# A change to a kernel

A Trainium2 kernel in raw Bass. Each change is traced through the code before it is run; then its result is given, and at the end why.

## The inputs

From the reference program:

~~~python
kernel_name = 'mk_flamingo_gated_d1_seqx_r8_3b777a'
~~~

The reference program's inputs, by name, type and shape:

~~~text
x: float32 [4, 256, 128]
ctx_2048: float32 [4, 256, 256]
mask_BxS2_fk1: float32 [4, 256]
g_xattn: float32 [1]
g_ffn: float32 [1]
L0_xattn_W_src: float32 [256, 256]
L0_xattn_b_src: float32 [256]
L0_xattn_W_tgt: float32 [128, 128]
L0_xattn_b_tgt: float32 [128]
L0_xattn_W_out: float32 [128, 256]
L0_xattn_b_out: float32 [128]
L0_ffn_router_w: float32 [128, 8]
L0_ffn_router_b: float32 [8]
L0_ffn_w1: float32 [8, 128, 1024]
L0_ffn_b1: float32 [8, 1024]
L0_ffn_w2: float32 [8, 512, 128]
L0_ffn_b2: float32 [8, 128]
~~~

## The kernel

This version passes the check below.

~~~python
import concourse.bass as bass
from concourse import mybir
from contextlib import ExitStack
B, S, D, F = 4, 256, 128, 256
H, HD = 8, 16
HP = 32
G, HG = 2, 4
P = 128
N = B * S
NT = N // P
E, HID = 8, 512
ROUTED = NT + E - 1
HC = HID // P
PAY = D + 1
EPS = 1e-5
MASKED = -2.0 ** 100
NOWHERE = 4 * N
A_ID, A_WK, A_BQK, A_MASK, A_GATES, A_END = 0, 128, 640, 644, 652, 654
B_WQ, B_RW, B_RB, B_TRI, B_THR, B_PRI, B_ROW, B_TILE, B_TROW = 0, 256, 264, 272, 400, 464, 472, 488, 608
B_END = 623
WARM_UP = 58
VPAD_SET, QBD_SET, FILL_SET = 5, 6, 8
C_WV, C_WOX, C_WOA, C_BV, C_BO, C_END = 0, 256, 384, 512, 640, 768
assert B_TROW + ROUTED == B_END
def build(nc, x, ctxT, mask_row, key_mask, query_mask, pack_a, pack_b, pack_c, w1, b1, w2, b2, out):
    f32, f32r, bf16, i32 = mybir.dt.float32, mybir.dt.float32r, mybir.dt.bfloat16, mybir.dt.int32
    ALU, ACT, AX = mybir.AluOpType, mybir.ActivationFunctionType, mybir.AxisListType
    ds = bass.ds
    slots = nc.dram_tensor("slots", (E * N + P, PAY), f32).ap()
    x1_dram = nc.dram_tensor("x1_dram", (N, D), f32).ap()
    with ExitStack() as ctx:
        def sb(name, shape, dt=f32):
            return ctx.enter_context(nc.sbuf_tensor(name, shape, dt))
        def sem(name):
            return ctx.enter_context(nc.semaphore(name))
        a_sb = sb("a_sb", [P, A_END])
        ident = a_sb[:, A_ID:A_ID + P]
        b_sb = sb("b_sb", [P, B_END])
        wq_sb = b_sb[:, B_WQ:B_WQ + G * P]
        rw_sb, rb_sb = b_sb[:, B_RW:B_RW + E], b_sb[:, B_RB:B_RB + E]
        c_sb = sb("c_sb", [P, C_END])
        wv_sb = c_sb[:, C_WV:C_WV + 2 * D].rearrange("p (f d) -> p f d", f=2)
        wox_sb, woa_sb = c_sb[:, C_WOX:C_WOX + D], c_sb[:, C_WOA:C_WOA + D]
        bv_sb, bo_sb = c_sb[:, C_BV:C_BV + D], c_sb[:, C_BO:C_BO + D]
        maskcol_sb = sb("maskcol_sb", [P, NT])
        tg = sb("tg", [P, 2])
        warm = sb("warm", [1, 2])
        w1_sb = sb("w1_sb", [P, E * 2 * HID])
        w2_sb = sb("w2_sb", [P, E * HC * D])
        b2_sb = sb("b2_sb", [P, E * D])
        tri_bf = sb("tri_bf", [P, P], bf16)
        ones_bf = sb("ones_bf", [P, P], bf16)
        ones_f = sb("ones_f", [P, E])
        stats = sb("stats", [P, NT, 6])
        mv = sb("mv", [P, NT, 2])
        veps = sb("veps", [P, NT])
        rstd = sb("rstd", [P, NT])
        stats2 = sb("stats2", [P, NT, 6])
        mv2 = sb("mv2", [P, NT, 2])
        veps2 = sb("veps2", [P, NT])
        rstd2 = sb("rstd2", [P, NT])
        half_neg = sb("half_neg", [P, NT])
        xnT = sb("xnT", [P, N])
        k1 = sb("k1", [P, G, N])
        q1 = sb("q1", [P, G, N])
        k1r = sb("k1r", [P, G, N], f32r)
        q1r = sb("q1r", [P, G, N], f32r)
        vpad = sb("vpad", [P, NT, H, HP])
        negmax = sb("negmax", [P, 2, G, 2, P])
        q2 = sb("q2", [P, 2, G, S])
        x1 = sb("x1", [P, NT, D])
        qbd = sb("qbd", [P, 2, G, HG, S])
        probs = sb("probs", [P, G, 2, HG, S])
        o_sb = sb("o_sb", [P, G * S])
        rec = sb("rec", [P, 4, HG])
        attn = sb("attn", [P, 2, G, HG * HD])
        attnT = sb("attnT", [P, S])
        bot = sb("bot", [P, D])
        pay = sb("pay", [P, NT, PAY])
        xn2T = sb("xn2T", [P, S])
        xb = sb("xb", [P, NT, D])
        early = sb("early", [P, E * 2 * HID])
        b1_sb = early
        taken = [0]
        def carve(*shape):
            n = 1
            for d in shape:
                n *= d
            v = early[:, taken[0]:taken[0] + n]
            taken[0] += n
            return v.rearrange("p (a b) -> p a b", a=shape[0]) if len(shape) == 2 else v
        ctx_sb, maskkq, xn, x_sb = carve(2, N), carve(2, N), carve(NT, D), carve(NT, D)
        bmv = carve(NT, D)
        wk_sb = a_sb[:, A_WK:A_WK + 2 * G * P].rearrange("p (f o) -> p f o", f=2)
        bqk_sb = a_sb[:, A_BQK:A_BQK + 2 * G].rearrange("p (s g) -> p s g", s=2)
        assert taken[0] <= E * 2 * HID
        mask4, masked4 = [probs[0:HG, g, 0, :, :].rearrange("p j t -> p (j t)") for g in range(2)]
        gsb, asb = k1[:, 0, :].rearrange("p (a b) -> p a b", a=2), k1[:, 1, :].rearrange("p (a b) -> p a b", a=2)
        sg, u = q1[:, 0, :].rearrange("p (a b) -> p a b", a=2), q1[:, 1, :].rearrange("p (a b) -> p a b", a=2)
        gT = xb[:, :, :].rearrange("p t d -> p (t d)").rearrange("p (a b) -> p a b", a=2)
        lg = sb("lg", [P, 2, E])
        lmax = sb("lmax", [P, 2])
        hit = sb("hit", [P, 2, E])
        key = sb("key", [P, 2, E])
        kmax = sb("kmax", [P, 2])
        onehot = sb("onehot", [P, NT, E], bf16)
        before = sb("before", [P, NT + 1, E], bf16)
        over = sb("over", [P, E, E])
        ntile = sb("ntile", [P, E])
        ends = sb("ends", [P, E])
        place = sb("place", [P, 2, E])
        placed = sb("placed", [P, 2, E])
        posf = sb("posf", [P, 2])
        pos = sb("pos", [P, NT], i32)
        past = sb("past", [P, ROUTED, E])
        npast = sb("npast", [P, ROUTED])
        expert = sb("expert", [P, ROUTED], i32)
        skip = sb("skip", [P, E])
        skipped = sb("skipped", [P, ROUTED, E])
        rowsum = sb("rowsum", [P, ROUTED])
        rowplus = sb("rowplus", [P, ROUTED])
        first_row = sb("first_row", [P, ROUTED], i32)
        fill = sb("fill", [P, PAY])
        xs = sb("xs", [P, 2, PAY])
        ids = sb("ids", [P, ROUTED], i32)
        x1g = sb("x1g", [P, 2, D])
        xT = sb("xT", [P, 2, P])
        yb = sb("yb", [P, 2, D])
        res = sb("res", [P, 2, D])
        bank = [ctx.enter_context(nc.psum_tensor(f"bank{i}", [P, 512], f32)) for i in range(8)]
        x_in, mask_in, a_in, b_in, c_in = map(sem, "x_in mask_in a_in b_in c_in".split())
        w1_in, w2_in, b1_in = map(sem, "w1_in w2_in b1_in".split())
        pool_set, chain, bot_rdy, achain = map(sem, "pool_set dve_step bot_rdy act_step".split())
        masked_rdy, var_rdy, rstd_rdy, xn_rdy = map(sem, "masked_rdy var_rdy rstd_rdy xn_rdy".split())
        ctx_in, kmask_in, qmask_in, masked_in = [[sem(f"{name}{half}") for half in range(2)] for name in
                                                 "ctx_in kmask_in qmask_in masked_in".split()]
        xnT_ps, xnT_rdy, kq_ps, kq_rdy, kqr_rdy, v_ps, v_rdy, bmv_rdy, tg_rdy, xb_rdy = map(
            sem, "xnT_ps xnT_rdy kq_ps kq_rdy kqr_rdy v_ps v_rdy bmv_rdy tg_rdy xb_rdy".split())
        s1_ps, max_rdy, mt_ps, q2_rdy, qbd_rdy, s2_ps, exp_rdy, av_ps, o_rdy = map(
            sem, "s1_ps max_rdy mt_ps q2_rdy qbd_rdy s2_ps exp_rdy av_ps o_rdy".split())
        sum_ps, attn_rdy, proj_ps, var2_rdy, rstd2_rdy, xn2_rdy, xn2T_ps, xn2T_rdy, lg_ps, lg_rdy, hot_rdy = map(
            sem, "sum_ps attn_rdy proj_ps var2_rdy rstd2_rdy xn2_rdy xn2T_ps xn2T_rdy lg_ps lg_rdy hot_rdy".split())
        rank_ps, pos_rdy, expert_rdy, row_rdy, filled, id_rdy, sent, b2t_rdy, x1_rdy, x1_out, maskcol_rdy, col_rdy = map(
            sem, "rank_ps pos_rdy expert_rdy row_rdy filled id_rdy sent b2t_rdy x1_rdy x1_out maskcol_rdy col_rdy".split())
        oT_ps, norm_rdy, aT_ps = map(sem, "oT_ps norm_rdy aT_ps".split())
        ids_rdy, yb_rdy, x1g_clear = map(sem, "ids_rdy yb_rdy x1g_clear".split())
        x1g_in = [sem("x1g_in0"), sem("x1g_in1")]
        xs_in = [sem("xs_in0"), sem("xs_in1")]
        out_done = [sem("out_done0"), sem("out_done1")]
        xT_ps, xT_rdy, hg_ps, ha_ps, g_rdy, a_rdy, sg_rdy, u_rdy, gT_ps, gT_rdy, y_ps, fin_rdy = map(
            sem, "xT_ps xT_rdy hg_ps ha_ps g_rdy a_rdy sg_rdy u_rdy gT_ps gT_rdy y_ps fin_rdy".split())
        block = ctx.enter_context(nc.Block())
        STEPS = range(-2, ROUTED + 1)
        def is_tile(i):
            return 0 <= i < ROUTED
        def columns(half):
            return slice(half * 512, half * 512 + 512)
        @block.sync
        def _(sp):
            def load_context(half):
                sp.dma_start(ctx_sb[:, :, columns(half)],
                             ctxT.rearrange("(f p) t -> p f t", p=P)[:, :, columns(half)]).then_inc(ctx_in[half], 16)
            sp.dma_start(x_sb, x.rearrange("(t p) d -> p t d", p=P)).then_inc(x_in, 16)
            load_context(0)
            sp.wait_ge(kmask_in[0], 16)
            sp.dma_start(b_sb[:, :], pack_b).then_inc(b_in, 16)
            sp.dma_start(maskkq[:, 1, columns(0)], query_mask[:, columns(0)]).then_inc(qmask_in[0], 16)
            sp.dma_start(c_sb[:, :], pack_c).then_inc(c_in, 16)
            load_context(1)
            sp.dma_start(maskkq[:, 1, columns(1)], query_mask[:, columns(1)]).then_inc(qmask_in[1], 16)
            sp.wait_ge(masked_in[1], 16)
            sp.dma_start(w1_sb[:, :].rearrange("p (e f) -> p e f", e=E), w1.rearrange("e p f -> p e f")).then_inc(w1_in, 16)
            sp.dma_start(w2_sb[:, :].rearrange("p (e c d) -> p e c d", e=E, c=HC),
                         w2.rearrange("e (c p) d -> p e c d", p=P)).then_inc(w2_in, 16)
            sp.wait_ge(v_rdy, NT)
            sp.wait_ge(kq_rdy, 8)
            sp.wait_ge(xb_rdy, 1)
            sp.dma_start(b1_sb[:, :], b1.rearrange("e f -> (e f)").partition_broadcast(P)).then_inc(b1_in, 16)
            sp.dma_start(b2_sb[:, :], b2.rearrange("e f -> (e f)").partition_broadcast(P)).then_inc(b1_in, 16)
            for b in range(B):
                sp.wait_ge(x1_rdy, b + 1)
                sp.dma_start(x1_dram[b * S:(b + 1) * S, :].rearrange("(t p) d -> p t d", p=P),
                             x1[:, 2 * b:2 * b + 2, :]).then_inc(x1_out, 16)
            sp.wait_ge(row_rdy, 1)
            sp.wait_ge(sent, 16 * NT)
            def load(i):
                r = sp.value_load(first_row[0:1, ds(i, 1)], min_val=0, max_val=E * N)
                if i >= 2:
                    sp.wait_ge(xT_ps, i - 1)
                    sp.wait_ge(ids_rdy, i - 1)
                sp.dma_start(xs[:, i % 2, :], slots[ds(r, P), :]).then_inc(xs_in[i % 2], 16)
            for i in range(ROUTED):
                load(i)
            for par in range(2):
                sp.wait_ge(out_done[par], 16 * ((ROUTED + 1 - par) // 2))
        @block.gpsimd
        def _(pool):
            nc.gpsimd.memset(ones_bf[:, :], 1.0).then_inc(pool_set, 1)
            nc.gpsimd.memset(half_neg[:, :], -0.5).then_inc(pool_set, 1)
            nc.gpsimd.memset(negmax[:, :, :, :, :], 0.0).then_inc(pool_set, 1)
            nc.gpsimd.memset(vpad[:, :, :, HD:HD + 1], 1.0).then_inc(pool_set, 1)
            nc.gpsimd.memset(vpad[:, :, :, HD + 1:HP], 0.0).then_inc(pool_set, 1)
            pool.wait_ge(pool_set, 2)
            pool.wait_ge(var_rdy, 1)
            for t in (0, 4):
                nc.gpsimd.tensor_tensor(rstd[:, t:t + 4], veps[:, t:t + 4], half_neg[:, t:t + 4], ALU.pow).then_inc(rstd_rdy, 1)
            nc.gpsimd.memset(qbd[:, :, :, :, :], 0.0).then_inc(pool_set, 1)
            nc.gpsimd.memset(fill[:, 0:D], 0.0).then_inc(pool_set, 1)
            nc.gpsimd.iota(fill[:, D:PAY].bitcast(i32), pattern=[[0, 1]], base=NOWHERE,
                           channel_multiplier=0).then_inc(pool_set, 1)
            nc.gpsimd.iota(pay[:, :, D:PAY].bitcast(i32), pattern=[[P, NT], [0, 1]], base=0,
                           channel_multiplier=1).then_inc(id_rdy, 1)
            nc.gpsimd.memset(x1g[:, :, :], 0.0).then_inc(x1g_clear, 1)
            nc.gpsimd.memset(before[:, 0, :], 0.0).then_inc(pool_set, 1)
            nc.gpsimd.memset(ones_f[:, :], 1.0).then_inc(pool_set, 1)
            pool.wait_ge(a_in, 16)
            nc.gpsimd.tensor_copy(maskcol_sb[:, :], a_sb[:, A_MASK:A_MASK + NT]).then_inc(maskcol_rdy, 1)
            pool.wait_ge(c_in, 16)
            pool.wait_ge(maskcol_rdy, 1)
            nc.gpsimd.tensor_tensor(bmv, bv_sb.unsqueeze(1).broadcast_to([P, NT, D]),
                                    maskcol_sb[:, :].unsqueeze(2).broadcast_to([P, NT, D]), ALU.mult).then_inc(bmv_rdy, 1)
            pool.wait_ge(tg_rdy, 1)
            nc.gpsimd.tensor_scalar(bot[:, :], bo_sb, tg[:, 0:1], None, ALU.mult).then_inc(bot_rdy, 1)
            pool.wait_ge(bot_rdy, 1)
            pool.wait_ge(x_in, 16)
            nc.gpsimd.tensor_tensor(xb[:, :, :], x_sb, bot[:, :].unsqueeze(1).broadcast_to([P, NT, D]), ALU.add).then_inc(xb_rdy, 1)
            pool.wait_ge(pool_set, FILL_SET)
            pool.dma_start(slots.rearrange("(i p) d -> p i d", p=P),
                           fill[:, :].unsqueeze(1).broadcast_to([P, E * N // P + 1, PAY])).then_inc(filled, 16)
            pool.wait_ge(b_in, 16)
            nc.gpsimd.tensor_copy(tri_bf[:, :], b_sb[:, B_TRI:B_TRI + P]).then_inc(pool_set, 1)
            def scatter_rows(b):
                pool.wait_ge(pos_rdy, b + 1)
                for t in range(2 * b, 2 * b + 2):
                    pool.indirect_dma_start(out=slots, out_offset=bass.IndirectOffsetOnAxis(ap=pos[:, t:t + 1], axis=0),
                                            in_=pay[:, t, :], in_offset=None).then_inc(sent, 16)
            for b in range(B):
                if b >= 2:
                    scatter_rows(b - 2)
                pool.wait_ge(var2_rdy, b + 1)
                nc.gpsimd.tensor_tensor(rstd2[:, 2 * b:2 * b + 2], veps2[:, 2 * b:2 * b + 2], half_neg[:, 0:2],
                                        ALU.pow).then_inc(rstd2_rdy, 1)
                if b == 0:
                    pool.wait_ge(b1_in, 32)
                    nc.gpsimd.tensor_scalar(b2_sb[:, :], b2_sb[:, :], tg[:, 1:2], None, ALU.mult).then_inc(b2t_rdy, 1)
                    pool.wait_ge(filled, 16)
                    pool.wait_ge(id_rdy, 1)
            for b in range(B - 2, B):
                scatter_rows(b)
            pool.wait_ge(x1_out, 16 * B)
            pool.wait_ge(x1g_clear, 1)
            for s in STEPS:
                i = s - 1
                if is_tile(i):
                    pool.wait_ge(fin_rdy, i + 1)
                    pool.indirect_dma_start(out=out, out_offset=bass.IndirectOffsetOnAxis(ap=ids[:, i:i + 1], axis=0),
                                            in_=res[:, i % 2, :], in_offset=None, bounds_check=N - 1,
                                            oob_is_err=False).then_inc(out_done[i % 2], 16)
                i = s + 1
                if is_tile(i):
                    pool.wait_ge(ids_rdy, i + 1)
                    pool.indirect_dma_start(out=x1g[:, i % 2, :], out_offset=None, in_=x1_dram,
                                            in_offset=bass.IndirectOffsetOnAxis(ap=ids[:, i:i + 1], axis=0),
                                            bounds_check=N - 1, oob_is_err=False).then_inc(x1g_in[i % 2], 16)
        @block.scalar
        def _(act):
            act.dma_start(mask4[:, :], mask_row.partition_broadcast(HG)).then_inc(mask_in, 16)
            for half in range(2):
                act.dma_start(maskkq[:, 0, columns(half)], key_mask[:, columns(half)]).then_inc(kmask_in[half], 16)
                if half == 0:
                    act.dma_start(a_sb[:, :], pack_a).then_inc(a_in, 16)
                    act.wait_ge(masked_rdy, 1)
                act.wait_ge(kmask_in[half], 16)
                act.dma_start(maskkq[HD + 1::HP, 0, columns(half)], masked4[:, columns(half)]).then_inc(masked_in[half], 16)
            act.wait_ge(pool_set, 1)
            nc.scalar.activation(warm[:, 0:1], ones_bf[0:1, 0:1], ACT.Exp).then_inc(achain, 1)
            def copy_xnT(half):
                act.wait_ge(xnT_ps, half + 1)
                nc.scalar.activation(xnT[:, columns(half)], bank[XNT_BANK[half]][:, :], ACT.Copy).then_inc(xnT_rdy, 1)
            def round_blocks(first, last):
                for n in range(first, last):
                    side, g, half = BLOCKS[n]
                    src, dst = ((k1, k1r), (q1, q1r))[side]
                    act.wait_ge(kq_rdy, n + 1)
                    nc.scalar.activation(dst[:, g, columns(half)], src[:, g, columns(half)], ACT.Copy).then_inc(kqr_rdy, 1)
            copy_xnT(0)
            round_blocks(0, 4)
            copy_xnT(1)
            act.wait_ge(a_in, 16)
            nc.scalar.activation(tg[:, :], a_sb[:, A_GATES:A_GATES + 2], ACT.Tanh).then_inc(tg_rdy, 1)
            act.wait_ge(pool_set, QBD_SET)
            def spread_queries(b, heads):
                act.wait_ge(q2_rdy, b + 1)
                if b >= 2:
                    act.wait_ge(s2_ps, 8 * (b - 1))
                for j in heads:
                    nc.scalar.activation(qbd[HP * j:HP * (j + 1), b % 2, :, j, :], q2[HP * j:HP * (j + 1), b % 2, :, :],
                                         ACT.Copy).then_inc(qbd_rdy, 1)
            def exponentials(b, g, ns):
                if b >= 1:
                    act.wait_ge(av_ps, 2 * (b - 1) + g + 1)
                for n in ns:
                    st, hf = n // 2, n % 2
                    m = 8 * b + 4 * g + n
                    act.wait_ge(s2_ps, m + 1)
                    nc.scalar.activation(probs[:, g, st, 2 * hf:2 * hf + 2, :].rearrange("p j t -> p (j t)"),
                                         bank[4 + m % 2][:, :], ACT.Exp, scale=HD ** -0.5).then_inc(exp_rdy, 1)
            spread_queries(0, range(HG))
            round_blocks(4, 7)
            for b in range(B + 2):
                if b < B:
                    exponentials(b, 0, [0, 1])
                if b >= 2:
                    act.wait_ge(xn2T_ps, b - 1)
                    nc.scalar.activation(xn2T[:, :], bank[1][:, 0:S], ACT.Copy).then_inc(xn2T_rdy, 1)
                if b < B:
                    exponentials(b, 0, [2, 3])
                if b == 0:
                    round_blocks(7, 8)
                elif b + 1 < B:
                    spread_queries(b + 1, [0, 1])
                if b < B:
                    exponentials(b, 1, [0, 1])
                if b == 0:
                    spread_queries(1, [0, 1])
                if 1 <= b <= B:
                    act.wait_ge(aT_ps, b)
                    if b >= 2:
                        act.wait_ge(proj_ps, b - 1)
                    nc.scalar.activation(attnT[:, :], bank[7][:, 0:S], ACT.Copy).then_inc(attn_rdy, 1)
                if b < B:
                    exponentials(b, 1, [2, 3])
                if b + 1 < B:
                    spread_queries(b + 1, [2, 3])
                if b < B:
                    act.wait_ge(av_ps, 2 * b + 2)
                    if b >= 1:
                        act.wait_ge(oT_ps, b)
                    nc.scalar.activation(o_sb[:, :], bank[6][:, :], ACT.Copy).then_inc(o_rdy, 1)
                if b == B - 1:
                    nc.scalar.activation(warm[:, 1:2], ones_bf[0:1, 0:1], ACT.Sigmoid).then_inc(achain, 1)
            for s in STEPS:
                i = s + 2
                if is_tile(i):
                    act.wait_ge(xT_ps, i + 1)
                    if i >= 2:
                        act.wait_ge(ha_ps, i - 1)
                    nc.scalar.activation(xT[:, i % 2, :], bank[4][:, 0:P], ACT.Copy).then_inc(xT_rdy, 1)
                i = s + 1
                if is_tile(i):
                    act.wait_ge(g_rdy, i + 1)
                    if i >= 2:
                        act.wait_ge(u_rdy, i - 1)
                    nc.scalar.activation(sg[:, i % 2, :], gsb[:, i % 2, :], ACT.Sigmoid).then_inc(sg_rdy, 1)
                i = s
                if is_tile(i):
                    act.wait_ge(gT_ps, i + 1)
                    if i >= 2:
                        act.wait_ge(y_ps, i - 1)
                    nc.scalar.activation(gT[:, i % 2, :], bank[5][:, :], ACT.Copy).then_inc(gT_rdy, 1)
        @block.vector
        def _(dve):
            linked = [0]
            def link(ins):
                ins.then_inc(chain, 1)
                linked[0] += 1
                dve.wait_ge(chain, linked[0])
            dve.wait_ge(mask_in, 16)
            nc.vector.tensor_scalar(masked4[:, :], mask4[:, :], 0.0, MASKED, ALU.is_equal, ALU.mult).then_inc(masked_rdy, 1)
            dve.wait_ge(x_in, 16)
            for t in range(NT):
                last = nc.vector.bn_stats(stats[:, t, :], x_sb[:, t, :])
                if t < NT - 1:
                    last.then_inc(chain, 1)
                    linked[0] += 1
            link(last)
            for t in range(NT):
                last = nc.vector.bn_aggr(mv[:, t, :], stats[:, t, :])
            link(last)
            nc.vector.tensor_scalar(veps[:, :], mv[:, :, 1], EPS, None, ALU.add).then_inc(var_rdy, 1)
            def keys_queries(n):
                side, g, half = BLOCKS[n]
                cols = slice(half * 512, half * 512 + 512)
                dve.wait_ge(kq_ps, n + 1)
                dve.wait_ge((masked_in, qmask_in)[side][half], 16)
                nc.vector.scalar_tensor_tensor((k1, q1)[side][:, g, cols], bank[KQ_BANK[n]][:, :],
                                               bqk_sb[:, 1 - side, g:g + 1], maskkq[:, side, cols],
                                               ALU.add, ALU.mult).then_inc(kq_rdy, 1)
            def masked_values(half):
                dve.wait_ge(bmv_rdy, 1)
                dve.wait_ge(v_ps, half + 1)
                for t in range(4 * half, 4 * half + 4):
                    nc.vector.scalar_tensor_tensor(vpad[:, t, :, 0:HD],
                                                   bank[V_BANK[t // 4]][:, t % 4 * D:t % 4 * D + D].rearrange("p (h d) -> p h d", h=H),
                                                   maskcol_sb[:, t:t + 1], bmv[:, t, :].rearrange("p (h d) -> p h d", h=H),
                                                   ALU.mult, ALU.add).then_inc(v_rdy, 1)
            def maxima(b, g, heads=range(HG)):
                if b >= 2 and g == 0:
                    dve.wait_ge(mt_ps, b - 1)
                for j in heads:
                    dve.wait_ge(s1_ps, (2 * b + g) * HG + j + 1)
                    nc.vector.tensor_reduce(negmax[:, b % 2, g, :, HP * j + HD], bank[j][:, :].rearrange("p (t s) -> p t s", t=2),
                                            AX.X, ALU.max, negate=True).then_inc(max_rdy, 1)
            def shift_queries(b):
                dve.wait_ge(mt_ps, b + 1)
                if b >= 2:
                    dve.wait_ge(qbd_rdy, HG * (b - 1))
                nc.vector.tensor_tensor(q2[:, b % 2, :, :], q1[:, :, b * S:(b + 1) * S],
                                        bank[3][:, :].rearrange("p (g t) -> p g t", g=G), ALU.add).then_inc(q2_rdy, 1)
            def normalise(b):
                dve.wait_ge(oT_ps, b + 1)
                o = bank[7][:, :].rearrange("p (n j c) -> p n j c", n=4, j=HG)
                link(nc.vector.reciprocal(rec[:, :, :], o[:, :, :, HD]))
                if b >= 1:
                    dve.wait_ge(aT_ps, b)
                for g in range(G):
                    nc.vector.tensor_tensor(attn[:, :, g, :].rearrange("p t (j d) -> p t j d", j=HG),
                                            o[:, 2 * g:2 * g + 2, :, 0:HD],
                                            rec[:, 2 * g:2 * g + 2, :].unsqueeze(3).broadcast_to([P, 2, HG, HD]),
                                            ALU.mult).then_inc(norm_rdy, 1)
            def residual(b):
                dve.wait_ge(proj_ps, b + 1)
                dve.wait_ge(xb_rdy, 1)
                nc.vector.scalar_tensor_tensor(x1[:, 2 * b:2 * b + 2, :],
                                               bank[7][:, 0:2 * D].rearrange("p (t d) -> p t d", t=2), tg[:, 0:1],
                                               xb[:, 2 * b:2 * b + 2, :], ALU.mult, ALU.add).then_inc(x1_rdy, 1)
                dve.wait_ge(x1_rdy, b + 1)
                nc.vector.bn_stats(stats2[:, 2 * b, :], x1[:, 2 * b, :]).then_inc(chain, 1)
                linked[0] += 1
                link(nc.vector.bn_stats(stats2[:, 2 * b + 1, :], x1[:, 2 * b + 1, :]))
                nc.vector.bn_aggr(mv2[:, 2 * b, :], stats2[:, 2 * b, :])
                link(nc.vector.bn_aggr(mv2[:, 2 * b + 1, :], stats2[:, 2 * b + 1, :]))
                nc.vector.tensor_scalar(veps2[:, 2 * b:2 * b + 2], mv2[:, 2 * b:2 * b + 2, 1], EPS, None,
                                        ALU.add).then_inc(var2_rdy, 1)
            def second_norm(b):
                dve.wait_ge(rstd2_rdy, b + 1)
                for t in range(2 * b, 2 * b + 2):
                    nc.vector.tensor_scalar(pay[:, t, 0:D], x1[:, t, :], mv2[:, t, 0:1], rstd2[:, t:t + 1],
                                            ALU.subtract, ALU.mult).then_inc(xn2_rdy, 1)
            def route(b):
                dve.wait_ge(lg_ps, b + 1)
                nc.vector.tensor_tensor(lg[:, :, :], bank[2][:, 0:2 * E].rearrange("p (t e) -> p t e", t=2),
                                        rb_sb[:, :].unsqueeze(1).broadcast_to([P, 2, E]), ALU.add).then_inc(lg_rdy, 1)
                dve.wait_ge(lg_rdy, b + 1)
                link(nc.vector.tensor_reduce(lmax[:, :], lg[:, :, :], AX.X, ALU.max))
                link(nc.vector.tensor_tensor(hit[:, :, :], lg[:, :, :], lmax[:, :].unsqueeze(2).broadcast_to([P, 2, E]), ALU.is_equal))
                link(nc.vector.tensor_tensor(key[:, :, :], hit[:, :, :],
                                             b_sb[:, B_PRI:B_PRI + E].unsqueeze(1).broadcast_to([P, 2, E]), ALU.mult))
                link(nc.vector.tensor_reduce(kmax[:, :], key[:, :, :], AX.X, ALU.max))
                nc.vector.tensor_tensor(onehot[:, 2 * b:2 * b + 2, :], key[:, :, :],
                                        kmax[:, :].unsqueeze(2).broadcast_to([P, 2, E]), ALU.is_equal).then_inc(hot_rdy, 1)
            def places(b):
                dve.wait_ge(hot_rdy, b + 1)
                for t in range(2 * b, 2 * b + 2):
                    nc.vector.tensor_tensor(before[:, t + 1, :], before[:, t, :], onehot[:, t, :], ALU.add).then_inc(col_rdy, 1)
                    dve.wait_ge(col_rdy, t + 1)
                dve.wait_ge(rank_ps, b + 1)
                link(nc.vector.tensor_tensor(place[:, :, :], bank[2][:, 32:32 + 2 * E].rearrange("p (t e) -> p t e", t=2),
                                             b_sb[:, B_ROW:B_ROW + 2 * E].rearrange("p (t e) -> p t e", t=2), ALU.add))
                link(nc.vector.tensor_tensor(placed[:, :, :], place[:, :, :], onehot[:, 2 * b:2 * b + 2, :], ALU.mult))
                link(nc.vector.tensor_reduce(posf[:, :], placed[:, :, :], AX.X, ALU.add))
                nc.vector.tensor_copy(pos[:, 2 * b:2 * b + 2], posf[:, :]).then_inc(pos_rdy, 1)
            dve.wait_ge(a_in, 16)
            keys_queries(0)
            keys_queries(1)
            for t in range(NT):
                dve.wait_ge(rstd_rdy, t // 4 + 1)
                nc.vector.tensor_scalar(xn[:, t, :], x_sb[:, t, :], mv[:, t, 0:1], rstd[:, t:t + 1],
                                        ALU.subtract, ALU.mult).then_inc(xn_rdy, 1)
            keys_queries(2)
            keys_queries(3)
            dve.wait_ge(pool_set, VPAD_SET)
            maxima(0, 0)
            maxima(0, 1)
            shift_queries(0)
            for n in range(4, 7):
                keys_queries(n)
            masked_values(0)
            maxima(1, 0)
            keys_queries(7)
            maxima(1, 1)
            dve.wait_ge(b_in, 16)
            for b in range(B + 2):
                if b >= 2:
                    route(b - 2)
                if b + 1 < B:
                    shift_queries(b + 1)
                if 1 <= b <= B:
                    normalise(b - 1)
                if b >= 2:
                    places(b - 2)
                if b + 2 < B:
                    maxima(b + 2, 0)
                if b == 0:
                    masked_values(1)
                if 1 <= b <= B:
                    residual(b - 1)
                if b + 2 < B:
                    maxima(b + 2, 1, [0, 1])
                if 1 <= b <= B:
                    second_norm(b - 1)
                if b + 2 < B:
                    maxima(b + 2, 1, [2, 3])
            total = bank[0][:, 0:E]
            link(nc.vector.tensor_tensor(over[:, :, :], total.unsqueeze(2).broadcast_to([P, E, E]),
                                         b_sb[:, B_THR:B_THR + E * E].rearrange("p (e k) -> p e k", e=E), ALU.is_gt))
            link(nc.vector.tensor_reduce(ntile[:, :], over[:, :, :], AX.X, ALU.add))
            nc.vector.tensor_scalar(skip[:, :], ntile[:, :], -float(P), float(N), ALU.mult, ALU.add).then_inc(chain, 1)
            linked[0] += 1
            link(nc.vector.tensor_tensor_scan(ends[:, :], ones_f[:, :], ntile[:, :], 0.0, ALU.mult, ALU.add))
            link(nc.vector.tensor_tensor(past[:, :, :], ends[:, :].unsqueeze(1).broadcast_to([P, ROUTED, E]),
                                         b_sb[:, B_TILE:B_TROW].rearrange("p (i e) -> p i e", i=ROUTED), ALU.is_le))
            link(nc.vector.tensor_tensor(skipped[:, :, :], past[:, :, :], skip[:, :].unsqueeze(1).broadcast_to([P, ROUTED, E]),
                                         ALU.mult))
            link(nc.vector.tensor_reduce(rowsum[:, :], skipped[:, :, :], AX.X, ALU.add))
            link(nc.vector.tensor_tensor(rowplus[:, :], rowsum[:, :], b_sb[:, B_TROW:B_END], ALU.add))
            nc.vector.tensor_scalar(first_row[:, :], rowplus[:, :], float(E * N), None, ALU.min).then_inc(row_rdy, 1)
            link(nc.vector.tensor_reduce(npast[:, :], past[:, :, :], AX.X, ALU.add))
            nc.vector.tensor_scalar(expert[:, :], npast[:, :], float(E - 1), None, ALU.min).then_inc(expert_rdy, 1)
            dve.wait_ge(expert_rdy, 1)
            dve.wait_ge(b2t_rdy, 1)
            def dve_expert(i):
                return dve.value_load(expert[0:1, i:i + 1], min_val=0, max_val=E - 1)
            e = []
            for s in STEPS:
                i = s + 2
                if is_tile(i):
                    dve.wait_ge(xs_in[i % 2], 16 * (i // 2 + 1))
                    nc.vector.tensor_copy(ids[:, ds(i, 1)], xs[:, i % 2, D:PAY].bitcast(i32)).then_inc(ids_rdy, 1)
                i = s + 1
                if is_tile(i):
                    if i == 0:
                        dve.wait_ge(b1_in, 32)
                    if i == 0:
                        e.append(dve_expert(0))
                    dve.wait_ge(hg_ps, i + 1)
                    nc.vector.tensor_tensor(gsb[:, i % 2, :], bank[2 * (i % 2)][:, :],
                                            b1_sb[:, ds(e[i] * (2 * HID) + HID, HID)], ALU.add).then_inc(g_rdy, 1)
                    dve.wait_ge(ha_ps, i + 1)
                    nc.vector.tensor_tensor(asb[:, i % 2, :], bank[2 * (i % 2) + 1][:, :],
                                            b1_sb[:, ds(e[i] * (2 * HID), HID)], ALU.add).then_inc(a_rdy, 1)
                    if i + 1 < ROUTED:
                        e.append(dve_expert(i + 1))
                    dve.wait_ge(a_rdy, i + 1)
                    dve.wait_ge(sg_rdy, i + 1)
                    if i >= 2:
                        dve.wait_ge(gT_ps, i - 1)
                    nc.vector.tensor_tensor(u[:, i % 2, :], asb[:, i % 2, :], sg[:, i % 2, :], ALU.mult).then_inc(u_rdy, 1)
                i = s - 1
                if is_tile(i):
                    dve.wait_ge(y_ps, i + 1)
                    nc.vector.scalar_tensor_tensor(yb[:, i % 2, :], bank[6 + i % 2][:, 0:D], tg[:, 1:2],
                                                   b2_sb[:, ds(e[i] * D, D)], ALU.mult, ALU.add).then_inc(yb_rdy, 1)
                    dve.wait_ge(x1g_in[i % 2], 16 * (i // 2 + 1))
                    if i >= 2:
                        dve.wait_ge(out_done[i % 2], 16 * (i // 2))
                    dve.wait_ge(yb_rdy, i + 1)
                    nc.vector.tensor_tensor(res[:, i % 2, :], yb[:, i % 2, :], x1g[:, i % 2, :],
                                            ALU.add).then_inc(fin_rdy, 1)
        @block.tensor
        def _(pe):
            pe.wait_ge(pool_set, 1)
            for n in range(WARM_UP):
                nc.tensor.matmul(bank[0][:, 0:P], ones_bf[:, :], ones_bf[:, :], start=True, stop=True)
            def project(n):
                side, g, half = BLOCKS[n]
                cols = slice(half * 512, half * 512 + 512)
                if side == 0:
                    for f in range(2):
                        mm = nc.tensor.matmul(bank[KQ_BANK[n]][:, :], wk_sb[:, f, g * P:(g + 1) * P], ctx_sb[:, f, cols],
                                              start=f == 0, stop=f == 1)
                else:
                    mm = nc.tensor.matmul(bank[KQ_BANK[n]][:, :], wq_sb[:, g * P:(g + 1) * P], xnT[:, cols], start=True, stop=True)
                mm.then_inc(kq_ps, 1)
            def transpose_xn(half):
                for t in range(4 * half, 4 * half + 4):
                    pe.wait_ge(xn_rdy, t + 1)
                    mm = nc.tensor.transpose(bank[XNT_BANK[half]][:, t % 4 * P:t % 4 * P + P], xn[:, t, :], ident)
                mm.then_inc(xnT_ps, 1)
            def project_values(half):
                pe.wait_ge(kq_rdy, (3, 8)[half])
                for t in range(4 * half, 4 * half + 4):
                    for f in range(2):
                        mm = nc.tensor.matmul(bank[V_BANK[half]][:, t % 4 * D:t % 4 * D + D], ctx_sb[:, f, t * P:(t + 1) * P],
                                              wv_sb[:, f, :], start=f == 0, stop=f == 1)
                mm.then_inc(v_ps, 1)
            pe.wait_ge(a_in, 16)
            pe.wait_ge(ctx_in[0], 16)
            project(0)
            project(1)
            transpose_xn(0)
            pe.wait_ge(b_in, 16)
            pe.wait_ge(xnT_rdy, 1)
            project(2)
            project(3)
            pe.wait_ge(kq_rdy, 1)
            transpose_xn(1)
            def scores_for_max(b, groups=range(G)):
                for g in groups:
                    n = 2 * b + g
                    for tt in range(2):
                        for j in range(HG):
                            if tt == 0 and n >= 1:
                                pe.wait_ge(max_rdy, (n - 1) * HG + j + 1)
                            if tt == 0 and g == 0 and j == 2 and b >= 4:
                                pe.wait_ge(pos_rdy, b - 3)
                            if tt == 0 and g == 0 and j == 3 and b >= 1:
                                pe.wait_ge(q2_rdy, b)
                            q0 = b * S + tt * P
                            mm = nc.tensor.matmul(bank[j][:, tt * S:(tt + 1) * S], q1r[HP * j:HP * (j + 1), g, q0:q0 + P],
                                                  k1r[HP * j:HP * (j + 1), g, b * S:(b + 1) * S], start=True, stop=True)
                            if tt == 1:
                                mm.then_inc(s1_ps, 1)
            def transpose_max(b):
                pe.wait_ge(max_rdy, 2 * HG * (b + 1))
                for g in range(G):
                    for tt in range(2):
                        c = (2 * g + tt) * P
                        mm = nc.tensor.transpose(bank[3][:, c:c + P], negmax[:, b % 2, g, tt, :], ident)
                mm.then_inc(mt_ps, 1)
            def scores(b, g, ns):
                pe.wait_ge(qbd_rdy, HG * (b + 1))
                for n in ns:
                    st, hf = n // 2, n % 2
                    m = 8 * b + 4 * g + n
                    if m >= 2:
                        pe.wait_ge(exp_rdy, m - 1)
                    k0 = b * S + st * P
                    nc.tensor.matmul(bank[4 + m % 2][:, :], k1[:, g, k0:k0 + P],
                                     qbd[:, b % 2, g, 2 * hf:2 * hf + 2, :].rearrange("p j t -> p (j t)"),
                                     start=True, stop=True).then_inc(s2_ps, 1)
            def values(b, g):
                if g == 0 and b >= 1:
                    pe.wait_ge(o_rdy, b)
                for st in range(2):
                    pe.wait_ge(exp_rdy, 8 * b + 4 * g + 2 * st + 2)
                    for j in range(HG):
                        mm = nc.tensor.matmul(bank[6][HP * j:HP * (j + 1), g * S:(g + 1) * S], vpad[:, 2 * b + st, HG * g + j, :],
                                              probs[:, g, st, j, :], start=st == 0, stop=st == 1)
                mm.then_inc(av_ps, 1)
            def transpose_output(b):
                pe.wait_ge(o_rdy, b + 1)
                if b >= 1:
                    pe.wait_ge(x1_rdy, b)
                else:
                    pe.wait_ge(v_rdy, NT)
                for n in range(4):
                    mm = nc.tensor.transpose(bank[7][:, n * P:(n + 1) * P], o_sb[:, n * P:(n + 1) * P], ident)
                mm.then_inc(oT_ps, 1)
            def transpose_attention(b):
                pe.wait_ge(norm_rdy, 2 * (b + 1))
                for tt in range(2):
                    mm = nc.tensor.transpose(bank[7][:, tt * P:(tt + 1) * P], attn[:, tt, :, :].rearrange("p g c -> p (g c)"), ident)
                mm.then_inc(aT_ps, 1)
            def output_projection(b):
                pe.wait_ge(attn_rdy, b + 1)
                for tt in range(2):
                    t0 = b * S + tt * P
                    o = bank[7][:, tt * D:(tt + 1) * D]
                    nc.tensor.matmul(o, xnT[:, t0:t0 + P], wox_sb, start=True, stop=False)
                    mm = nc.tensor.matmul(o, attnT[:, tt * P:(tt + 1) * P], woa_sb, start=False, stop=True)
                mm.then_inc(proj_ps, 1)
            def transpose_norm(b):
                pe.wait_ge(xn2_rdy, 2 * (b + 1))
                pe.wait_ge(max_rdy, 2 * HG * min(b + 4, B))
                for tt in range(2):
                    mm = nc.tensor.transpose(bank[1][:, tt * P:tt * P + P], pay[:, 2 * b + tt, 0:D], ident)
                mm.then_inc(xn2T_ps, 1)
            def router(b):
                pe.wait_ge(xn2T_rdy, b + 1)
                for tt in range(2):
                    mm = nc.tensor.matmul(bank[2][:, tt * E:(tt + 1) * E], xn2T[:, tt * P:(tt + 1) * P], rw_sb,
                                          start=True, stop=True)
                mm.then_inc(lg_ps, 1)
            def ranks(b):
                pe.wait_ge(hot_rdy, b + 1)
                pe.wait_ge(pool_set, 11)
                r = bank[2][:, 32:32 + 2 * E].rearrange("p (t e) -> p t e", t=2)
                nc.tensor.matmul(r, tri_bf[:, :], onehot[:, 2 * b:2 * b + 2, :], start=True, stop=False)
                pe.wait_ge(col_rdy, 2 * b + 1)
                mm = nc.tensor.matmul(r, ones_bf[:, :], before[:, 2 * b:2 * b + 2, :], start=False, stop=True)
                if b == B - 1:
                    pe.wait_ge(col_rdy, NT)
                    mm = nc.tensor.matmul(bank[0][:, 0:E], ones_bf[:, :], before[:, NT, :], start=True, stop=True)
                mm.then_inc(rank_ps, 1)
            pe.wait_ge(kqr_rdy, 4)
            scores_for_max(0, [0])
            pe.wait_ge(ctx_in[1], 16)
            pe.wait_ge(kq_rdy, 2)
            project(4)
            scores_for_max(0, [1])
            pe.wait_ge(xnT_rdy, 2)
            project(5)
            pe.wait_ge(kq_rdy, 4)
            project(6)
            transpose_max(0)
            scores_for_max(1, [0])
            pe.wait_ge(c_in, 16)
            project_values(0)
            pe.wait_ge(kq_rdy, 6)
            for b in range(B + 2):
                if b < B:
                    scores(b, 0, [0, 1])
                if b >= 2:
                    transpose_norm(b - 2)
                if b < B:
                    scores(b, 0, [2])
                if b >= 2:
                    router(b - 2)
                if b < B:
                    scores(b, 0, [3])
                if b == 0:
                    pe.wait_ge(kq_rdy, 7)
                    project(7)
                    scores_for_max(1, [1])
                elif b + 1 < B:
                    transpose_max(b + 1)
                if 1 <= b <= B:
                    transpose_output(b - 1)
                if b < B:
                    pe.wait_ge(v_rdy, NT if b >= 2 else NT // 2)
                    values(b, 0)
                if b >= 2:
                    ranks(b - 2)
                if b < B:
                    scores(b, 1, [0, 1])
                if b == 0:
                    transpose_max(1)
                if 1 <= b <= B:
                    transpose_attention(b - 1)
                if b == 0:
                    pe.wait_ge(kqr_rdy, 8)
                if b + 2 < B:
                    scores_for_max(b + 2, [0])
                if b < B:
                    scores(b, 1, [2, 3])
                if b == 0:
                    project_values(1)
                if 1 <= b <= B:
                    output_projection(b - 1)
                if b < B:
                    values(b, 1)
                if b + 2 < B:
                    scores_for_max(b + 2, [1])
            def pe_expert(i):
                return pe.value_load(expert[0:1, i:i + 1], min_val=0, max_val=E - 1)
            e = []
            for s in STEPS:
                i = s + 2
                if is_tile(i):
                    pe.wait_ge(xs_in[i % 2], 16 * (i // 2 + 1))
                    if i >= 1:
                        pe.wait_ge(xT_rdy, i)
                    nc.tensor.transpose(bank[4][:, 0:P], xs[:, i % 2, 0:D], ident).then_inc(xT_ps, 1)
                i = s + 1
                if is_tile(i):
                    if i == 0:
                        pe.wait_ge(w1_in, 16)
                        pe.wait_ge(expert_rdy, 1)
                        e.append(pe_expert(0))
                    pe.wait_ge(xT_rdy, i + 1)
                    if i >= 2:
                        pe.wait_ge(a_rdy, i - 1)
                    nc.tensor.matmul(bank[2 * (i % 2)][:, :], xT[:, i % 2, :], w1_sb[:, ds(e[i] * (2 * HID) + HID, HID)],
                                     start=True, stop=True).then_inc(hg_ps, 1)
                    nc.tensor.matmul(bank[2 * (i % 2) + 1][:, :], xT[:, i % 2, :], w1_sb[:, ds(e[i] * (2 * HID), HID)],
                                     start=True, stop=True).then_inc(ha_ps, 1)
                    if i + 1 < ROUTED:
                        e.append(pe_expert(i + 1))
                i = s
                if is_tile(i):
                    pe.wait_ge(u_rdy, i + 1)
                    if i >= 1:
                        pe.wait_ge(gT_rdy, i)
                    for c in range(HC):
                        mm = nc.tensor.transpose(bank[5][:, c * P:(c + 1) * P], u[:, i % 2, c * P:(c + 1) * P], ident)
                    mm.then_inc(gT_ps, 1)
                i = s - 1
                if is_tile(i):
                    if i == 0:
                        pe.wait_ge(w2_in, 16)
                    pe.wait_ge(gT_rdy, i + 1)
                    if i >= 2:
                        pe.wait_ge(fin_rdy, i - 1)
                    for c in range(HC):
                        mm = nc.tensor.matmul(bank[6 + i % 2][:, 0:D], gT[:, i % 2, c * P:(c + 1) * P],
                                              w2_sb[:, ds(e[i] * (HC * D) + c * D, D)], start=c == 0, stop=c == HC - 1)
                    mm.then_inc(y_ps, 1)
BLOCKS = [(0, 0, 0), (0, 1, 0), (1, 0, 0), (1, 1, 0), (0, 0, 1), (0, 1, 1), (1, 0, 1), (1, 1, 1)]
KQ_BANK = [4, 5, 6, 7, 5, 4, 7, 7]
XNT_BANK = [0, 4]
V_BANK = [6, 7]
def pad_heads(a):
    import numpy as np
    a = a.reshape(a.shape[:-1] + (H, HD))
    return np.concatenate([a, np.zeros(a.shape[:-1] + (HP - HD,), a.dtype)], -1).reshape(a.shape[:-2] + (H * HP,))
def shape_constants():
    import numpy as np
    f = np.float32
    c = np.zeros((P, B_END - B_TRI), f)
    o = -B_TRI
    c[:, o + B_TRI:o + B_TRI + P] = np.triu(np.ones((P, P), f), 1)
    c[:, o + B_THR:o + B_THR + E * E] = np.tile(np.arange(E) * P, E)
    c[:, o + B_PRI:o + B_PRI + E] = E - np.arange(E)
    c[:, o + B_ROW:o + B_ROW + 2 * E] = np.tile(np.arange(E) * N, 2)
    c[:, o + B_TILE:o + B_TROW] = np.repeat(np.arange(ROUTED), E)
    c[:, o + B_TROW:o + B_END] = np.arange(ROUTED) * P
    return c
def kernel(x, ctx_2048, mask_BxS2_fk1, g_xattn, g_ffn, L0_xattn_W_src, L0_xattn_b_src, L0_xattn_W_tgt, L0_xattn_b_tgt,
           L0_xattn_W_out, L0_xattn_b_out, L0_ffn_router_w, L0_ffn_router_b, L0_ffn_w1, L0_ffn_b1, L0_ffn_w2, L0_ffn_b2):
    import numpy as np
    import concourse.bacc as bacc
    from concourse.bass_utils import run_bass_kernel_spmd as run
    a = np.asarray
    consts = shape_constants()
    mask = a(mask_BxS2_fk1).reshape(1, N)
    w_src, b_src, w_out = a(L0_xattn_W_src), a(L0_xattn_b_src), a(L0_xattn_W_out)
    row = np.arange(P) % HP
    key_mask, query_mask = np.zeros((P, N), np.float32), np.zeros((P, N), np.float32)
    key_mask[row < HD], key_mask[row == HD] = mask, 1
    query_mask[row < HD], query_mask[row == HD + 1] = mask, 1
    bq = pad_heads(a(L0_xattn_b_tgt)).reshape(G, P).T.copy()
    bk = pad_heads(b_src[:D]).reshape(G, P).T.copy()
    bq[row == HD + 1] = 1
    bk[(row == HD) | (row == HD + 1)] = 1
    def by_rows(m):
        return m.reshape(-1, P, m.shape[1]).transpose(1, 0, 2).reshape(P, -1)
    def on_all(v):
        return np.broadcast_to(v, (P, v.size))
    arrays = {
        "x": a(x).reshape(N, D),
        "ctxT": a(ctx_2048).reshape(N, F).T,
        "mask_row": mask.reshape(N), "key_mask": key_mask, "query_mask": query_mask,
        "pack_a": np.concatenate([np.eye(P, dtype=np.float32), by_rows(pad_heads(w_src[:D].T)), bq, bk, mask.reshape(NT, P).T,
                                  on_all(a(g_xattn)), on_all(a(g_ffn))], 1),
        "pack_b": np.concatenate([pad_heads(a(L0_xattn_W_tgt).T), a(L0_ffn_router_w),
                                  on_all(a(L0_ffn_router_b)), consts], 1),
        "pack_c": np.concatenate([by_rows(w_src[D:].T), w_out[:, :D].T, w_out[:, D:].T, on_all(b_src[D:]),
                                  on_all(a(L0_xattn_b_out))], 1),
        "w1": a(L0_ffn_w1), "b1": a(L0_ffn_b1), "w2": a(L0_ffn_w2), "b2": a(L0_ffn_b2),
    }
    nc = bacc.Bacc("TRN2", target_bir_lowering=False, num_devices=1)
    arrays = {f"in_{k}": np.ascontiguousarray(v) for k, v in arrays.items()}
    args = [nc.dram_tensor(k, v.shape, mybir.dt.from_np(v.dtype), kind="ExternalInput").ap() for k, v in arrays.items()]
    out = nc.dram_tensor("out_0", (N, D), mybir.dt.float32, kind="ExternalOutput").ap()
    build(nc, *args, out)
    r = run(nc, [arrays], core_ids=[0])
    return np.asarray(r.results[0]["out_0"]).reshape(B, S, D)
~~~

## The check

Each version is built for the chip and then run in the instruction-level simulator with its race detector on. The run must end, and the outputs must be finite and agree with the reference within bounds. A version can fail by a data race, a semaphore race, a deadlock, NaN or inf, wrong values, a read of memory that it has not written, or a refusal by the build. The simulator fills memory that was never written with NaN and refuses most reads of bytes that still belong to an earlier tile.

## Change 1, to the kernel above

~~~diff
--- before.py
+++ after.py
@@ -161,14 +161,17 @@
                 sp.dma_start(ctx_sb[:, :, columns(half)],
                              ctxT.rearrange("(f p) t -> p f t", p=P)[:, :, columns(half)]).then_inc(ctx_in[half], 16)
             sp.dma_start(x_sb, x.rearrange("(t p) d -> p t d", p=P)).then_inc(x_in, 16)
+            sp.dma_start(maskkq[:, 0, columns(0)], key_mask[:, columns(0)]).then_inc(kmask_in[0], 16)
             load_context(0)
             sp.wait_ge(kmask_in[0], 16)
             sp.dma_start(b_sb[:, :], pack_b).then_inc(b_in, 16)
             sp.dma_start(maskkq[:, 1, columns(0)], query_mask[:, columns(0)]).then_inc(qmask_in[0], 16)
+            sp.dma_start(maskkq[:, 0, columns(1)], key_mask[:, columns(1)]).then_inc(kmask_in[1], 16)
             sp.dma_start(c_sb[:, :], pack_c).then_inc(c_in, 16)
             load_context(1)
             sp.dma_start(maskkq[:, 1, columns(1)], query_mask[:, columns(1)]).then_inc(qmask_in[1], 16)
-            sp.wait_ge(masked_in[1], 16)
+            sp.wait_ge(kmask_in[1], 16)
+            sp.dma_start(maskkq[HD + 1::HP, 0, columns(1)], masked4[:, columns(1)]).then_inc(masked_in[1], 16)
             sp.dma_start(w1_sb[:, :].rearrange("p (e f) -> p e f", e=E), w1.rearrange("e p f -> p e f")).then_inc(w1_in, 16)
             sp.dma_start(w2_sb[:, :].rearrange("p (e c d) -> p e c d", e=E, c=HC),
                          w2.rearrange("e (c p) d -> p e c d", p=P)).then_inc(w2_in, 16)
@@ -265,15 +268,12 @@
         @block.scalar
         def _(act):
             act.dma_start(mask4[:, :], mask_row.partition_broadcast(HG)).then_inc(mask_in, 16)
-            for half in range(2):
-                act.dma_start(maskkq[:, 0, columns(half)], key_mask[:, columns(half)]).then_inc(kmask_in[half], 16)
-                if half == 0:
-                    act.dma_start(a_sb[:, :], pack_a).then_inc(a_in, 16)
-                    act.wait_ge(masked_rdy, 1)
-                act.wait_ge(kmask_in[half], 16)
-                act.dma_start(maskkq[HD + 1::HP, 0, columns(half)], masked4[:, columns(half)]).then_inc(masked_in[half], 16)
             act.wait_ge(pool_set, 1)
             nc.scalar.activation(warm[:, 0:1], ones_bf[0:1, 0:1], ACT.Exp).then_inc(achain, 1)
+            act.dma_start(a_sb[:, :], pack_a).then_inc(a_in, 16)
+            act.wait_ge(masked_rdy, 1)
+            act.wait_ge(kmask_in[0], 16)
+            act.dma_start(maskkq[HD + 1::HP, 0, columns(0)], masked4[:, columns(0)]).then_inc(masked_in[0], 16)
             def copy_xnT(half):
                 act.wait_ge(xnT_ps, half + 1)
                 nc.scalar.activation(xnT[:, columns(half)], bank[XNT_BANK[half]][:, :], ACT.Copy).then_inc(xnT_rdy, 1)
@@ -461,12 +461,12 @@
                 link(nc.vector.tensor_reduce(posf[:, :], placed[:, :, :], AX.X, ALU.add))
                 nc.vector.tensor_copy(pos[:, 2 * b:2 * b + 2], posf[:, :]).then_inc(pos_rdy, 1)
             dve.wait_ge(a_in, 16)
-            keys_queries(0)
-            keys_queries(1)
-            for t in range(NT):
-                dve.wait_ge(rstd_rdy, t // 4 + 1)
-                nc.vector.tensor_scalar(xn[:, t, :], x_sb[:, t, :], mv[:, t, 0:1], rstd[:, t:t + 1],
-                                        ALU.subtract, ALU.mult).then_inc(xn_rdy, 1)
+            for half in range(2):
+                dve.wait_ge(rstd_rdy, half + 1)
+                for t in range(4 * half, 4 * half + 4):
+                    nc.vector.tensor_scalar(xn[:, t, :], x_sb[:, t, :], mv[:, t, 0:1], rstd[:, t:t + 1],
+                                            ALU.subtract, ALU.mult).then_inc(xn_rdy, 1)
+                keys_queries(half)
             keys_queries(2)
             keys_queries(3)
             dve.wait_ge(pool_set, VPAD_SET)
@@ -684,11 +684,10 @@
                     mm = nc.tensor.matmul(bank[0][:, 0:E], ones_bf[:, :], before[:, NT, :], start=True, stop=True)
                 mm.then_inc(rank_ps, 1)
             pe.wait_ge(kqr_rdy, 4)
-            scores_for_max(0, [0])
+            scores_for_max(0)
             pe.wait_ge(ctx_in[1], 16)
             pe.wait_ge(kq_rdy, 2)
             project(4)
-            scores_for_max(0, [1])
             pe.wait_ge(xnT_rdy, 2)
             project(5)
             pe.wait_ge(kq_rdy, 4)
~~~

### Trace

1. Hunks in the diff's order.
 - SP: gains `maskkq[:, 0, columns(0)]` and `columns(1)` loads (semaphores `kmask_in[0]`, `kmask_in[1]`). It loses `sp.wait_ge(masked_in[1], 16)`, and gains a wait on `kmask_in[1]` and a DMA from `masked4[:, columns(1)]` into `maskkq[HD + 1::HP, 0, columns(1)]` (`masked_in[1]`).
 - ACT: the two-trip loop goes. The warm-up Exp now precedes the `a_sb` load, and only the half-0 masked copy stays, after `masked_rdy` and `kmask_in[0]`.
 - DVE: xn tiles 0..3, block 0, xn tiles 4..7, block 1, instead of blocks 0 and 1 followed by all xn (`xn_rdy`, `kq_rdy`, banks 4 and 5).
 - PE: `scores_for_max(0)` runs both groups before `project(4)` (banks 0..3, bank 5, `s1_ps`, `max_rdy`).

2. Half-0 mask path. SP issues the key-mask load into `maskkq[:, 0, 0:512]`, reaching `kmask_in[0]` = 16. Two readers wait for it: SP with `sp.wait_ge(kmask_in[0], 16)` and ACT with the same count. Can another increment meet those waits? Only one DMA increments each `kmask_in` semaphore, so 16 means the full transfer, as the Trainium skill's DMA page requires. ACT then copies `masked4[:, 0:512]` onto partitions 17, 49, 81, 113, after the base load landed. The overwrite order closes on `act.wait_ge(kmask_in[0], 16)`, and the source on `act.wait_ge(masked_rdy, 1)`.

3. Half-1 mask path, destination. SP issues the key-mask load of columns 512..1023, then query and context loads, then waits `kmask_in[1]` at 16 before its masked copy into partitions 17, 49, 81, 113. The base rows have landed, so the two writes to those bytes are ordered. The destination closes there.

4. Half-1 mask path, source. The new line reads `masked4[:, columns(1)]`, which is `probs[0:4, 1, 0]` flattened. Its only early writer is DVE: `nc.vector.tensor_scalar(masked4[:, :], mask4[:, :], 0.0, MASKED, ...).then_inc(masked_rdy, 1)`, all 1024 columns, started after `mask_in` = 16. What makes SP's DMA follow that write? In the passing kernel ACT waited `masked_rdy` before both halves' copies, in program order. Now only ACT waits `masked_rdy`, and the half-1 copy is on SP.

5. Possible indirect order for step 4. SP's queue up to that DMA holds: x load, key mask 0, context 0, wait `kmask_in[0]`, pack_b, query mask 0, key mask 1, pack_c, context 1, query mask 1, wait `kmask_in[1]`. Both waits concern DMAs that SP itself issues without any earlier wait on DVE or ACT. `kmask_in[0]` was formerly incremented by an ACT DMA, but that ACT DMA did not follow `masked_rdy` either; in any case it now moved to SP. `kmask_in[1]` formerly came from an ACT DMA issued after `masked_rdy`; now it carries no such order. DVE's own start depends on `mask_in`, raised by an ACT-issued DMA, which SP never waits for. So no chain of semaphores joins the `masked4` write to SP's read. The Trainium skill's architecture page says that engines run in parallel and synchronise only through semaphores. The read and the write are unordered.

6. What would that read return? The mask-row DMA is first on ACT and small, and SP waits through at least two DMA completions. By the skill's DMA page a transfer pays roughly 2 µs fixed, so the write probably comes first in time and the value is probably right. That is timing, not order, and a race detector judges order. If the read did come first, it would meet unwritten bytes of `probs`.

7. Removed `sp.wait_ge(masked_in[1], 16)`. It guarded the start of `w1_in` and `w2_in`. `w1_sb` and `w2_sb` are buffers of their own, with no earlier user, so nothing there needed it. The `b1_sb` load aliases `early`, including `maskkq`, and still waits `kq_rdy` at 8, beyond the last mask readers. Closed.

8. Later reuse of `masked4`. `exponentials(0, 1, ...)` overwrites `probs[:, 1, 0]`. ACT first runs `round_blocks(4, 7)`, which waits `kq_rdy` at 5; block 4 on DVE waited `masked_in[1]` at 16. The copy's read has therefore finished before the overwrite. For `probs[:, 0]`, `mask4` was read by DVE before `masked_rdy`. Closed.

9. ACT order. The Exp waits `pool_set` at 1, raised by the first Pool memset, which waits on nothing. `a_in` follows, and DVE reaches `masked_rdy` without `a_in`. There is no cycle. The Pool `maskcol` copy and PE's `pe.wait_ge(a_in, 16)` are merely later.

10. DVE order, with PE. `rstd_rdy` becomes 1 and 2 from Pool's two pow instructions, gated by `var_rdy`, already raised. First trip: xn 0..3, then block 0 waits `kq_ps` 1 and `masked_in[0]`. PE issues `project(0)`, `project(1)` into banks 4 and 5 without needing DVE, then `transpose_xn(0)` needs `xn_rdy` 4. Last trip: xn 4..7, `xn_rdy` 8, then block 1. `transpose_xn(1)` writes bank 4 after `pe.wait_ge(kq_rdy, 1)`, when block 0 has been read. No deadlock.

11. PE order. `scores_for_max(0)` with g=0 brings `s1_ps` to 4. With g=1, tt=0, it waits `max_rdy` 1..4 from `maxima(0, 0)`, which DVE reaches after blocks 2 and 3. Those wait `kq_ps` 3 and 4, both already issued before. Group-1 operands are ready by `pe.wait_ge(kqr_rdy, 4)`. `project(4)` then waits `kq_rdy` 2 for bank 5. DVE's `shift_queries(0)` waits `mt_ps` 1, and PE reaches `transpose_max(0)` through `project(5)` and `project(6)`, whose waits `xnT_rdy` 2 and `kq_rdy` 4 are met without it. No cycle, and bank 0..3 reuse stays guarded by `max_rdy`.

12. Weighing. The moves on ACT, DVE and PE hold. The one fault is SP's read of `masked4[:, columns(1)]`, unordered with the DVE write since no `masked_rdy` reaches SP. It exists on every schedule as a missing order, while stale or unwritten data is only possible and unlikely in time. The forecast is a data race, reported on the `masked4` bytes.

Verdict before the run: it fails with a data race (chance of passing: 5 in 100).

### Result

The version failed with a data race.

~~~text
RaceCondition: Single-core race (core 0)
READ(probs) without proper synchronization with prior op WRITE(probs) which is DVE instruction #1, but this READ is only synchronized with DVE instructions through #0. The current op is SDMA packets on HWDGE queue of SP (qSPDynamicHW) engines 0,1,2,3 (#9 on engine 0).
Prior Instruction I-811 : DVE TensorScalarPtr wait:S[mask_in]>=16 out=[dt.float32@probs_set+2048:[[4096, 4], [1, 1024]]] in=[dt.float32@probs_set:[[4096, 4], [1, 1024]], 0, -1267650600228229400000000000000] op0=AluOpType.is_equal reverse0=False op1=AluOpType.mult reverse1=False apply_transpose=False is_tensor_scalar_addr=False is_scalar_tensor_tensor=False is_tensor_tensor_scan=False negate_second_output=False  update:S[masked_rdy]++1
Current Instruction I-63 :  SP DMACopy wait:S[kmask_in1]>=16 out=[dt.float32@early_set+141824:[[262144, 4], [1, 512]]] in=[dt.float32@probs_set+2560:[[4096, 4], [1, 512]]] queue=qSPDynamicHW mode=Copy oob_is_err=True cce_op=AluOpType.bypass single_packet=False ant_dge_precooked=False  update:S[masked_in1]+=16
~~~

## Trying a fix

Steps 4 and 5 found it. I-811 is the DVE write that raises `masked_rdy`; its output starts at 2048. I-63 is SP's copy, source start 2560, waiting only `kmask_in1`. Its read is ordered with DVE through #0, before write #1. SP needs its own `masked_rdy` wait.

~~~diff
--- before.py
+++ after.py
@@ -172,4 +172,5 @@
             sp.dma_start(maskkq[:, 1, columns(1)], query_mask[:, columns(1)]).then_inc(qmask_in[1], 16)
             sp.wait_ge(kmask_in[1], 16)
+            sp.wait_ge(masked_rdy, 1)
             sp.dma_start(maskkq[HD + 1::HP, 0, columns(1)], masked4[:, columns(1)]).then_inc(masked_in[1], 16)
             sp.dma_start(w1_sb[:, :].rearrange("p (e f) -> p e f", e=E), w1.rearrange("e p f -> p e f")).then_inc(w1_in, 16)
~~~

The added wait puts SP's read after the whole `masked4` write, which increments `masked_rdy` once. No cycle arises: DVE needs only `mask_in`, raised by ACT's first DMA, which waits on nothing. The count is only tested, so ACT's wait is unaffected. The half-0 copy already has both waits, and steps 8 to 11 hold for reuse, banks and order. A second fault hidden behind the first is the remaining risk, a small one. Chance of passing: 95 in 100.

The patched version passed the check.

The pass confirms that the missing order was the only fault the check met; the patched version was not run on a chip. The patch cures it: the copy now follows the write it reads, and every move of the change stays. It gives up only SP's freedom to issue that copy, and the `w1_sb` and `w2_sb` loads queued behind it, before `masked_rdy`. No hunk was tested alone, and no other place needs mending.

## Why change 1 failed

The deciding rule is the one cited in step 5: engines run in parallel, ordered only through semaphores.

In the passing kernel ACT waited `masked_rdy` in the half-0 trip, before issuing either masked copy; moving the second copy to SP left that wait behind.

On a chip the order is missing too, so the copy could take unwritten bytes into the key mask. The write probably lands first in time; not run.

The trace in hindsight. The forecast was right. Steps 4 and 5 decided it, and both hold. The likely timing in step 6 remains unmeasured. The patched version's pass supports, for the simulator, the closures in steps 7 to 11, since those other moves stay in it.

To carry over. When a DMA moves to another issuing engine's queue, list every wait that preceded it on the old queue, including one from an earlier loop trip, and check that the DMA is still ordered, by a wait on the new queue or through a chain of waits, after the producer of the source as well as after the earlier write of the destination.
